# A change to a kernel

A Trainium2 kernel in Tile for eight cores. Each change is traced through the code before it is run; then its result is given, and at the end why.

## The inputs

From the reference program:

~~~python
kernel_name = 'mk_prb_d1_jaxref_r4_e408e8'
_drawn_inputs = setup_float32
def setup_float32(seed: int=0):
    np.random.seed(seed)
    _w = jnp.asarray
    def _L0_attn_setup():
        import jax, jax.numpy as jnp
        import numpy as np
        EPS = 0.0001
        key = jax.random.key(0)
        ks = jax.random.split(key, 8)
        B, S, D, N = (4, 1024, 256, 64)
        return {'tokens': jax.random.normal(ks[0], (B, S, D), dtype=jnp.float32), 'norm_w': jnp.ones((D,), dtype=jnp.float32), 'W_in': jax.random.normal(ks[1], (N, D), dtype=jnp.float32) * (1.0 / np.sqrt(D)), 'b_in': jax.random.normal(ks[2], (N,), dtype=jnp.float32) * 0.02, 'W_out': jax.random.normal(ks[3], (D, N), dtype=jnp.float32) * (1.0 / np.sqrt(N)), 'b_out': jax.random.normal(ks[4], (D,), dtype=jnp.float32) * 0.02, 'W_skip': jax.random.normal(ks[5], (D, D), dtype=jnp.float32) * (1.0 / np.sqrt(D)), 'b_skip': jax.random.normal(ks[6], (D,), dtype=jnp.float32) * 0.02, 'log_decay': jnp.zeros((N,), dtype=jnp.float32)}
    _L0_attn_in = _L0_attn_setup()
    def _L0_ffn_setup():
        import jax, jax.numpy as jnp
        import numpy as np
        B, S, H, I, E = (2, 1024, 256, 128, 8)
        key = jax.random.key(0)
        ks = jax.random.split(key, 5)
        scale_h = 1.0 / np.sqrt(H)
        scale_i = 1.0 / np.sqrt(I)
        return {'hidden_states': jax.random.normal(ks[0], (B, S, H), dtype=jnp.float32), 'gate_w': jax.random.normal(ks[1], (E, H), dtype=jnp.float32) * scale_h, 'w_gate': jax.random.normal(ks[2], (E, I, H), dtype=jnp.float32) * scale_h, 'w_up': jax.random.normal(ks[3], (E, I, H), dtype=jnp.float32) * scale_h, 'w_down': jax.random.normal(ks[4], (E, H, I), dtype=jnp.float32) * scale_i}
    _L0_ffn_in = _L0_ffn_setup()
    _d = {'L0_attn_tokens': _L0_attn_in['tokens'], 'L0_attn_norm_w': _L0_attn_in['norm_w'], 'L0_attn_W_in': _L0_attn_in['W_in'], 'L0_attn_b_in': _L0_attn_in['b_in'], 'L0_attn_W_out': _L0_attn_in['W_out'], 'L0_attn_b_out': _L0_attn_in['b_out'], 'L0_attn_W_skip': _L0_attn_in['W_skip'], 'L0_attn_b_skip': _L0_attn_in['b_skip'], 'L0_attn_log_decay': _L0_attn_in['log_decay'], 'L0_ffn_gate_w': _L0_ffn_in['gate_w'], 'L0_ffn_w_gate': _L0_ffn_in['w_gate'], 'L0_ffn_w_up': _L0_ffn_in['w_up'], 'L0_ffn_w_down': _L0_ffn_in['w_down']}
    _x0 = _d['L0_attn_tokens']
    _d['L0_attn_tokens'] = jax.random.normal(jax.random.fold_in(jax.random.key(0), 1), (2, 2048, 256), dtype=_x0.dtype)
    del _x0
    return _d
def setup_float32(seed=0):
    import zlib
    import numpy as np
    out = dict(_drawn_inputs(seed))
    spreads = {'L0_attn_norm_w': (1.0, 0.2), 'L0_attn_log_decay': (0.0, 0.485)}
    factors = {'L0_attn_b_in': 3.839, 'L0_attn_b_out': 7.522, 'L0_attn_b_skip': 7.031}
    for name, (base, spread) in spreads.items():
        noise = np.random.default_rng([zlib.crc32(name.encode()), seed]).standard_normal(out[name].shape)
        drawn = base * np.exp(spread * noise) if base else spread * noise
        out[name] = jnp.asarray(drawn.astype(out[name].dtype))
    for name, factor in factors.items():
        out[name] = (out[name] * factor).astype(out[name].dtype)
    return out
def setup_inputs():
    return {k: jnp.asarray(v).astype(jnp.bfloat16) for k, v in setup_float32(0).items()}
~~~

## The kernel

This version passes the check below.

~~~python
from concourse import bass, mybir
from concourse.replica_groups import get_cc_xor_peer_info
ET = mybir.EngineType
AF = mybir.ActivationFunctionType
ALU = mybir.AluOpType
AX = mybir.AxisListType
BF = mybir.dt.bfloat16
F32 = mybir.dt.float32
EIGHT = ("core_a", "core_b", "hbm")
E1, E2 = 1e-5, 1e-4
def input_shard_spec():
    return {
        "L0_attn_tokens": ("core_a", ("core_b", "hbm"), None),
        "L0_ffn_w_gate": (EIGHT, None, None),
        "L0_ffn_w_up": (EIGHT, None, None),
        "L0_ffn_w_down": (EIGHT, None, None),
    }
def kernel(tc, ins, outs):
    nc = tc.nc
    with (
        tc.sbuf_pool(name="sb", bufs=1) as sb,
        tc.sbuf_pool(name="wk", bufs=4) as wk,
        tc.psum_pool(name="pa", bufs=3) as pa,
        tc.psum_pool(name="pg", bufs=5) as pg,
        tc.manual_schedule(),
    ):
        body(tc, ins, outs, sb, wk, pa, pg)
def body(tc, ins, outs, sb, wk, pa, pg):
    nc = tc.nc
    V, A, P, T = nc.vector, nc.scalar, nc.gpsimd, nc.tensor
    out = outs[0]
    x = ins["L0_attn_tokens"]
    of = out[:, :, :].rearrange("b s d -> (b s) d").rearrange("(r p i) d -> i p r d", r=8, i=4)
    def tl(shape, dt, name):
        return sb.tile(shape, dt, name=name)
    def ps(shape, dt, name):
        return pg.tile(shape, dt, name=name, tag="g")
    Wg = tl([128, 8, 256], BF, "Wg")
    Wu = tl([128, 8, 256], BF, "Wu")
    Wd = tl([128, 8, 256], BF, "Wd")
    FA = tl([8, 64], BF, "FA")
    every = [tl([128, 8, 256], BF, "every%d" % i) for i in range(4)]
    mo = [tl([128, 256], BF, "mo%d" % i) for i in range(4)]
    with tc.collective(
        replica_groups=[list(range(8))],
        shared_outs=[Wg[:], Wu[:], Wd[:], FA[:]] + [e[:] for e in every],
        sems=9,
    ) as cc:
        xt = tl([128, 4, 256], BF, "xt")
        xr = x[:, :, :].rearrange("b (p i) d -> p (b i) d", i=4)
        wgn = tl([128, 256], BF, "wgn")
        wun = tl([128, 256], BF, "wun")
        wdn = tl([128, 2, 128], BF, "wdn")
        gwn = tl([8, 256], BF, "gwn")
        wsn = tl([128, 2, 256], BF, "wsn")
        win = tl([64, 256], BF, "win")
        wo2 = tl([128, 2, 128], BF, "wo2")
        nw = tl([128, 2], BF, "nw")
        bin_ = tl([128, 1], BF, "bin_")
        ld = tl([128, 1], BF, "ld")
        ldr = ins["L0_attn_log_decay"][:].rearrange("(p o) -> p o", o=1)
        row = lambda n: ins[n][:].rearrange("(o p) -> o p", o=1)
        bbc = tl([128, 2, 256], BF, "bbc")
        for dst, src in (
            (xt[:, 0:2], xr[:, 0:2]),
            (xt[:, 2:4], xr[:, 2:4]),
            (wgn[:], ins["L0_ffn_w_gate"][0]),
            (gwn[:], ins["L0_ffn_gate_w"][:, :]),
            (wun[:], ins["L0_ffn_w_up"][0]),
            (wdn[:], ins["L0_ffn_w_down"][0].rearrange("(p j) i -> p j i", j=2)),
            (nw[:], ins["L0_attn_norm_w"][:].rearrange("(c p) -> p c", c=2)),
            (win[:], ins["L0_attn_W_in"][:, :]),
            (wsn[:], ins["L0_attn_W_skip"][:, :].rearrange("(c p) d -> p c d", p=128)),
            (wo2[:, :, 0:64], ins["L0_attn_W_out"][:, :].rearrange("(c p) n -> p c n", p=128)),
        ):
            nc.sync.dma_start(out=dst, in_=src)
        ones = tl([128, 512], BF, "ones")
        V.memset(ones[:], 1.0)
        one1 = tl([128, 1], F32, "one1")
        V.memset(one1[:], 1.0)
        scr = tl([128, 1], F32, "scr")
        A.activation(scr[:], one1[:], AF.Sqrt)
        ini = tl([128, 1], F32, "ini")
        V.memset(ini[0:64, :], 1.0)
        V.memset(ini[64:128, :], 0.0)
        eps = tl([128, 2], F32, "eps")
        V.memset(eps[:, 0:1], E1)
        V.memset(eps[:, 1:2], E1 * E2)
        csel = tl([64, 9], F32, "csel")
        V.memset(csel[:], 0.0)
        d0 = tl([64, 2, 4], F32, "d0")
        V.memset(d0[:], 0.0)
        wiT = tl([128, 2, 128], BF, "wiT")
        V.memset(wiT[:], 0.0)
        V.memset(bin_[0:64, :], 0.0)
        pid = V.partition_id()
        iot = tl([128, 128], F32, "iot")
        P.iota(iot[:], pattern=[[1, 128]], base=0, channel_multiplier=-1, allow_small_or_imprecise_dtypes=True)
        ident = tl([128, 128], BF, "ident")
        V.tensor_scalar(ident[:], iot[:], 0.0, None, ALU.is_equal)
        for dst, src in (
            (bin_[64:128, :], ins["L0_attn_b_in"][:].rearrange("(p o) -> p o", o=1)),
            (ld[0:64, :], ldr),
            (ld[64:128, :], ldr),
        ):
            P.dma_start(out=dst, in_=src)
        desc = tl([128, 8], F32, "desc")
        P.iota(desc[:], pattern=[[-1, 8]], base=8, channel_multiplier=0, allow_small_or_imprecise_dtypes=True)
        warm = pa.tile([128, 512], F32, name="warm", tag="a")
        for _ in range(4):
            T.matmul(warm[:], ones[:, :128], ones[:], start=True, stop=True)
        xT = tl([128, 2, 512], BF, "xT")
        mg = tl([128, 256], BF, "mg")
        mu = tl([128, 256], BF, "mu")
        md = tl([128, 256], BF, "md")
        def idle(n):
            for _ in range(n):
                T.matmul(warm[:, 0:128], ones[:, :128], ones[:, :128], start=True, stop=True)
        def trans(dst, src, i):
            for c in range(2):
                T.transpose(dst[:, c], src[:, i, c * 128 : c * 128 + 128], ident[:])
        def bcast(k, dst, src, pat="R p f -> S p R f"):
            inc = cc.remote_dma_broadcast_einops(dst[:], src[:], remote_sem=cc.sems[k], repeat=pat)
            cc.wait_inc(cc.sems[k], inc, acquire=[dst[:]])
        def cols(i, n=1):
            return slice(i * 128, (i + n) * 128)
        for i in range(2):
            xp = ps([128, 2, 128], BF, "xp%d" % i)
            trans(xp, xt, i)
            A.copy(xT[:, :, cols(i)], xp[:])
        wpg = ps([128, 256], BF, "wpg")
        for c in range(2):
            T.transpose(wpg[:, cols(c)], wgn[:, cols(c)], ident[:])
        A.copy(mg[:], wpg[:])
        bcast(0, Wg, mg)
        xp = ps([128, 2, 2, 128], BF, "xp2")
        for i in range(2):
            trans(xp[:, :, i], xt, 2 + i)
        A.copy(xT[:, :, cols(2)], xp[:, :, 0])
        gps = ps([128, 2, 8], BF, "gps")
        for c in range(2):
            T.transpose(gps[:, c], gwn[:, cols(c)], ident[:8, :8])
        wpu = ps([128, 256], BF, "wpu")
        for c in range(2):
            T.transpose(wpu[:, cols(c)], wun[:, cols(c)], ident[:])
        wpd = pa.tile([128, 256], BF, name="wpd", tag="a")
        for j in range(2):
            T.transpose(wpd[:, cols(j)], wdn[:, j], ident[:])
        st = tl([128, 4, 6], F32, "st")
        mv = tl([128, 4, 2], F32, "mv")
        gwT = tl([128, 2, 8], BF, "gwT")
        for i in range(4):
            V.bn_stats(st[:, i], xt[:, i])
        for i in range(4):
            V.bn_aggr(mv[:, i], st[:, i])
        V.tensor_copy(gwT[:], gps[:])
        sq = tl([128, 2, 4], F32, "sq")
        rs = tl([128, 2, 4], F32, "rs")
        A.activation(sq[:, 1], mv[:, :, 1], AF.Sqrt, scale=1.0 + E2, bias=eps[:, 1:2])
        A.activation(sq[:, 0], mv[:, :, 1], AF.Sqrt, bias=eps[:, 0:1])
        A.copy(xT[:, :, cols(3)], xp[:, :, 1])
        A.activation(scr[:], one1[:], AF.Silu)
        V.tensor_copy(mu[:], wpu[:])
        bcast(1, Wu, mu)
        G1 = ps([128, 8], F32, "G1")
        L = ps([128, 4, 8], F32, "L")
        for c in range(2):
            T.matmul(G1[:], ones[:, :128], gwT[:, c], start=(c == 0), stop=(c == 1))
        for i in range(4):
            for c in range(2):
                T.matmul(L[:, i], xT[:, c, cols(i)], gwT[:, c], start=(c == 0), stop=(c == 1))
        idle(4)
        ips = ps([128, 2, 64], BF, "ips")
        for c in range(2):
            T.transpose(ips[:, c], win[:, cols(c)], ident[:64, :64])
        V.reciprocal(rs[:, 1], sq[:, 1])
        lt = tl([128, 4, 8], F32, "lt")
        V.tensor_tensor(
            lt[:],
            mv[:, :, 0].unsqueeze(2).to_broadcast([128, 4, 8]),
            G1[:].unsqueeze(1).to_broadcast([128, 4, 8]),
            ALU.mult,
        )
        x2 = tl([128, 4, 256], BF, "x2")
        x2T = tl([128, 2, 512], BF, "x2T")
        def mkx2(i):
            V.tensor_scalar(x2[:, i], xt[:, i], mv[:, i, 0:1], rs[:, 1, i : i + 1], ALU.subtract, ALU.mult)
        nms = tl([128, 4], F32, "nms")
        V.scalar_tensor_tensor(nms[:], mv[:, :, 0], -1.0, rs[:, 1], ALU.mult, ALU.mult)
        P.tensor_scalar(x2[:, 3], xt[:, 3], rs[:, 1, 3:4], nms[:, 3:4], ALU.mult, ALU.add)
        mkx2(0)
        V.reciprocal(rs[:, 0], sq[:, 0])
        V.tensor_tensor(lt[:], L[:], lt[:], ALU.subtract)
        mkx2(1)
        mx = tl([128, 4], F32, "mx")
        V.tensor_reduce(mx[:], lt[:], AX.X, ALU.max)
        mkx2(2)
        tv = tl([128, 4], F32, "tv")
        V.tensor_tensor(tv[:], mx[:], rs[:, 0], ALU.mult)
        eq = tl([128, 4, 8], F32, "eq")
        V.tensor_tensor(eq[:], lt[:], mx[:].unsqueeze(2).to_broadcast([128, 4, 8]), ALU.is_equal)
        th = tl([128, 4], F32, "th")
        A.activation(th[:], tv[:], AF.Tanh, scale=0.5)
        x2p = [ps([128, 2, 128], BF, "x2p%d" % i) for i in range(2)]
        x2q = ps([128, 2, 2, 128], BF, "x2q")
        P.tensor_copy(wo2[:, :, 64:128], wo2[:, :, 0:64])
        nwf = tl([128, 2], F32, "nwf")
        P.tensor_copy(nwf[:], nw[:])
        swp = pa.tile([128, 3, 256], BF, name="swp", tag="a")
        trans(x2p[0], x2, 0)
        trans(x2p[1], x2, 1)
        V.tensor_copy(x2T[:, :, cols(0)], x2p[0][:])
        rq = tl([128, 4], F32, "rq")
        V.scalar_tensor_tensor(rq[:], rs[:, 0], 0.5, sq[:, 1], ALU.mult, ALU.mult)
        V.tensor_copy(x2T[:, :, cols(1)], x2p[1][:])
        G = tl([128, 2, 4], BF, "G")
        V.scalar_tensor_tensor(G[:, 0], th[:], 1.0, rq[:], ALU.add, ALU.mult)
        V.tensor_tensor(eq[:], eq[:], desc[:].unsqueeze(1).to_broadcast([128, 4, 8]), ALU.mult)
        V.tensor_tensor(wiT[:, :, 64:128], ips[:], nw[:].unsqueeze(2).to_broadcast([128, 2, 64]), ALU.mult)
        V.tensor_reduce(G[:, 1], eq[:], AX.X, ALU.max)
        for i in range(2):
            trans(x2q[:, :, i], x2, 2 + i)
        A.copy(x2T[:, :, 256:512].rearrange("p c (i t) -> p c i t", i=2), x2q[:])
        A.copy(md[:].rearrange("p (h j) -> p j h", j=2), wpd[:].rearrange("p (j h) -> p j h", j=2))
        bcast(2, Wd, md)
        P.dma_start(out=bbc[:, 0], in_=row("L0_attn_b_out").to_broadcast([128, 256]))
        P.dma_start(out=bbc[:, 1], in_=row("L0_attn_b_skip").to_broadcast([128, 256]))
        rps = pa.tile([128, 512], F32, name="rps", tag="a")
        cps = ps([128, 512], F32, "cps")
        for i in range(4):
            T.matmul(rps[:, cols(i)], G[:, 0, i : i + 1].to_broadcast([128, 128]), ident[:], start=True, stop=True)
        for i in range(4):
            T.matmul(cps[:, cols(i)], G[:, 1, i : i + 1].to_broadcast([128, 128]), ident[:], start=True, stop=True)
        for c in range(2):
            for k in range(2):
                T.transpose(swp[:, c, cols(k)], wsn[:, k, cols(c)], ident[:])
        for c in range(2):
            T.transpose(swp[:, 2, cols(c)], wo2[:, c], ident[:])
        cb = tl([128, 512], BF, "cb")
        dec = tl([128, 1], F32, "dec")
        A.copy(cb[:], cps[:])
        A.activation(dec[:], ld[:], AF.Tanh, scale=0.5)
        xsT = tl([128, 2, 512], BF, "xsT")
        mask = tl([128, 8, 512], BF, "mask")
        def mkxs(i):
            s = cols(i)
            V.tensor_tensor(xsT[:, :, s], x2T[:, :, s], rps[:, s].unsqueeze(1).to_broadcast([128, 2, 128]), ALU.mult)
        def mkmask(e):
            V.tensor_scalar(mask[:, e], cb[:], float(8 - e), None, ALU.is_equal)
        mkxs(0)
        mkxs(1)
        V.tensor_scalar(dec[:], dec[:], 0.5, 0.5, ALU.mult, ALU.add)
        for e in range(4):
            mkmask(e)
        ups = ps([128, 512], F32, "ups")
        for c in range(2):
            T.matmul(ups[:], wiT[:, c], x2T[:, c], start=(c == 0), stop=(c == 1))
        uT = tl([128, 512], BF, "uT")
        A.activation(
            uT[:].rearrange("n (p i) -> n i p", i=4), ups[:].rearrange("n (i p) -> n i p", i=4), AF.Identity, bias=bin_[:]
        )
        rb = tl([128, 256], BF, "rb")
        A.copy(rb[:], rps[:, 256:512])
        S = tl([128, 512], BF, "S")
        V.tensor_tensor_scan(S[:], dec[:].to_broadcast([128, 512]), uT[:], ini[:], ALU.mult, ALU.add)
        Sr = S[:].rearrange("n (p i) -> n i p", i=4)
        for i in range(2, 4):
            P.tensor_tensor(
                xsT[:, :, cols(i)], x2T[:, :, cols(i)],
                rb[:, cols(i - 2)].unsqueeze(1).to_broadcast([128, 2, 128]), ALU.mult,
            )
        xres = tl([128, 4, 256], F32, "xres")
        bsum = tl([128, 256], F32, "bsum")
        nmr = tl([128, 4], F32, "nmr")
        r1 = tl([128, 4], F32, "r1")
        P.tensor_tensor(nmr[:], mv[:, :, 0], rs[:, 0], ALU.mult)
        P.tensor_scalar(r1[:], rs[:, 0], 1.0, None, ALU.add)
        P.tensor_scalar(nmr[:], nmr[:], -1.0, None, ALU.mult)
        accs = {}
        wsT = tl([128, 2, 256], BF, "wsT")
        def acc(t):
            return accs[t][:]
        def skip(t):
            for c in range(2):
                T.matmul(acc(t), x2T[:, c, cols(t)], wsT[:, c], start=False, stop=False)
        steps = [(t, q, 4) for t in range(4) for q in (0, 4)][:7] + [(3, 4, 2), (3, 6, 2)]
        gu, hs, sgs, us = {}, {}, {}, {}
        def up(k, part):
            t, q, n = steps[k]
            ts = slice(t * 128, t * 128 + 128)
            p_ = ps([128, n, 128], F32, part)
            W = Wg if part == "g" else Wu
            for j in range(n):
                for c in range(2):
                    T.matmul(p_[:, j], W[:, q + j, c * 128 : c * 128 + 128], xsT[:, c, ts], start=(c == 0), stop=(c == 1))
            if part == "u" and k == 8:
                us[k] = p_
                return
            r_ = wk.tile([128, n, 128], BF, name="s" + part)
            if part == "g":
                A.activation(r_[:], p_[:], AF.Silu)
                sgs[k] = r_
            else:
                A.copy(r_[:], p_[:])
                us[k] = r_
        def hmul(k):
            t, q, n = steps[k]
            ts = slice(t * 128, t * 128 + 128)
            sm = wk.tile([128, n, 128], BF, name="sm")
            V.tensor_tensor(sm[:], sgs[k][:], mask[:, q : q + n, ts], ALU.mult)
            h = wk.tile([128, n, 128], BF, name="h")
            V.tensor_tensor(h[:], us[k][:], sm[:], ALU.mult)
            hs[k] = h
        def down(k, stop=False):
            t, q, n = steps[k]
            if q == 0:
                accs[t] = pa.tile([128, 256], F32, name="acc%d" % t, tag="a")
            for j in range(n):
                T.matmul(acc(t), hs[k][:, j], Wd[:, q + j], start=(q == 0 and j == 0), stop=(stop and j == n - 1))
        woS = tl([128, 256], BF, "woS")
        def states(t, stop):
            T.matmul(acc(t), Sr[:, t], woS[:], start=False, stop=stop)
        def res(t, d=slice(0, 256)):
            V.tensor_tensor(mo[t][:, d], accs[t][:, d], xres[:, t, d], ALU.add)
        def mkres(i):
            P.tensor_scalar(xres[:, i], xt[:, i], r1[:, i : i + 1], nmr[:, i : i + 1], ALU.mult, ALU.add)
            if i == 0:
                P.tensor_tensor(bsum[:], bbc[:, 0], bbc[:, 1], ALU.add)
            P.tensor_tensor(xres[:, i], xres[:, i], bsum[:], ALU.add)
        up(0, "g")
        up(0, "u")
        up(1, "g")
        up(1, "u")
        up(2, "g")
        fps = ps([1, 64], BF, "fps")
        T.transpose(fps[:], S[64:128, 511:512], ident[64:128, 64:128])
        up(2, "u")
        for c in range(2):
            A.activation(wsT[:, c], swp[:, c], AF.Copy, scale=nwf[:, c : c + 1])
        frow = tl([1, 64], BF, "frow")
        hmul(0)
        V.tensor_copy(frow[:], fps[:])
        bcast(3, FA, frow, "R p f -> S (R p) f")
        for i in range(4):
            mkres(i)
        for e in range(4, 8):
            mkmask(e)
        hmul(1)
        down(0)
        up(3, "g")
        up(3, "u")
        A.copy(woS[64:128, :], swp[64:128, 2])
        woT = tl([64, 256], BF, "woT")
        A.copy(woT[:], swp[0:64, 2])
        hmul(2)
        V.tensor_copy(d0[:, :, 1:4], S[0:64, 511:512].unsqueeze(2).to_broadcast([64, 2, 3]))
        down(1)
        up(4, "g")
        ftp = ps([64, 8], BF, "ftp")
        T.transpose(ftp[:], FA[:], ident[:8, :8])
        up(4, "u")
        fT = tl([64, 8], F32, "fT")
        V.tensor_copy(fT[:], ftp[:])
        V.tensor_tensor_scan(csel[:, 1:9], d0[:].rearrange("p a b -> p (a b)"), fT[:], 0.0, ALU.mult, ALU.add)
        V.memset(csel[:, 4:5], 0.0)
        car = tl([64, 1], F32, "car")
        V.tensor_copy(car[:], csel[:, bass.ds(pid, 1)])
        V.tensor_scalar(woS[0:64, :], woT[:], car[:], None, ALU.mult)
        hmul(3)
        down(2)
        skip(0)
        skip(1)
        states(0, True)
        up(5, "g")
        up(5, "u")
        res(0)
        hmul(4)
        down(3)
        states(1, True)
        up(6, "g")
        up(6, "u")
        res(1)
        hmul(5)
        down(4)
        skip(2)
        down(5)
        states(2, True)
        hmul(6)
        res(2)
        for k in (7, 8):
            up(k, "g")
            up(k, "u")
        down(6)
        skip(3)
        states(3, False)
        hmul(7)
        down(7)
        hmul(8)
        down(8, True)
        res(3)
        for arm in tc.SwitchCoreId([ET.Pool, ET.SP], n=128):
            r = arm.logical % 8
            if r:
                pi = get_cc_xor_peer_info(arm.logical, r)
                for i in range(4):
                    cc.remote_dma(
                        every[i][:, r], mo[i][:], remote_sem=cc.sems[4 + i + (i == 3 and r >= 4)],
                        pid=pi.peer_pid, routing_id=pi.peer_routing_id, dma_engine_mask=pi.peer_dma_mask,
                    )
            else:
                w = [bin(get_cc_xor_peer_info(arm.logical + q, q).peer_dma_mask).count("1") for q in range(1, 8)]
                cc.wait_entry_barrier(synchronizes=[e[:] for e in every])
                for i in range(3):
                    cc.wait_inc(cc.sems[4 + i], sum(w), acquire=[every[i][:]])
                cc.wait_inc(cc.sems[7], sum(w[:3]), acquire=[every[3][:, 1:4]])
                cc.wait_inc(cc.sems[8], sum(w[3:]), acquire=[every[3][:, 4:8]])
                for i in range(3):
                    nc.sync.dma_start(out=of[i][:, 0], in_=mo[i][:])
                    nc.sync.dma_start(out=of[i][:, 1:], in_=every[i][:, 1:])
                nc.sync.dma_start(out=of[3][:, 0], in_=mo[3][:])
                nc.sync.dma_start(out=of[3][:, 1:4], in_=every[3][:, 1:4])
                nc.sync.dma_start(out=of[3][:, 4:8], in_=every[3][:, 4:8])
~~~

## The check

Each version is built for the chip and then run in the instruction-level simulator with its race detector on. The run must end, and the outputs must be finite and agree with the reference within bounds. A version can fail by a data race, a semaphore race, a deadlock, NaN or inf, wrong values, a read of memory that it has not written, or a refusal by the build. The simulator fills memory that was never written with NaN and refuses most reads of bytes that still belong to an earlier tile. Tile gives a tile its slot at its first write; tiles of one tag take their slots in the order in which the code first writes them, while other ready work may be reordered; a deadlock over slots is found when the kernel is built.

## Change 1, to the kernel above

~~~diff
--- before.py
+++ after.py
@@ -40,7 +40,7 @@
     Wd = tl([128, 8, 256], BF, "Wd")
     FA = tl([8, 64], BF, "FA")
     every = [tl([128, 8, 256], BF, "every%d" % i) for i in range(4)]
-    mo = [tl([128, 256], BF, "mo%d" % i) for i in range(4)]
+    mo = [e[:, 0] for e in every]
     with tc.collective(
         replica_groups=[list(range(8))],
         shared_outs=[Wg[:], Wu[:], Wd[:], FA[:]] + [e[:] for e in every],
@@ -68,9 +68,9 @@
             (gwn[:], ins["L0_ffn_gate_w"][:, :]),
             (wun[:], ins["L0_ffn_w_up"][0]),
             (wdn[:], ins["L0_ffn_w_down"][0].rearrange("(p j) i -> p j i", j=2)),
+            (wsn[:], ins["L0_attn_W_skip"][:, :].rearrange("(c p) d -> p c d", p=128)),
             (nw[:], ins["L0_attn_norm_w"][:].rearrange("(c p) -> p c", c=2)),
             (win[:], ins["L0_attn_W_in"][:, :]),
-            (wsn[:], ins["L0_attn_W_skip"][:, :].rearrange("(c p) d -> p c d", p=128)),
             (wo2[:, :, 0:64], ins["L0_attn_W_out"][:, :].rearrange("(c p) n -> p c n", p=128)),
         ):
             nc.sync.dma_start(out=dst, in_=src)
@@ -154,11 +154,11 @@
         for i in range(4):
             V.bn_aggr(mv[:, i], st[:, i])
         V.tensor_copy(gwT[:], gps[:])
+        V.tensor_copy(xT[:, :, cols(3)], xp[:, :, 1])
         sq = tl([128, 2, 4], F32, "sq")
         rs = tl([128, 2, 4], F32, "rs")
         A.activation(sq[:, 1], mv[:, :, 1], AF.Sqrt, scale=1.0 + E2, bias=eps[:, 1:2])
         A.activation(sq[:, 0], mv[:, :, 1], AF.Sqrt, bias=eps[:, 0:1])
-        A.copy(xT[:, :, cols(3)], xp[:, :, 1])
         A.activation(scr[:], one1[:], AF.Silu)
         V.tensor_copy(mu[:], wpu[:])
         bcast(1, Wu, mu)
@@ -169,10 +169,11 @@
         for i in range(4):
             for c in range(2):
                 T.matmul(L[:, i], xT[:, c, cols(i)], gwT[:, c], start=(c == 0), stop=(c == 1))
-        idle(4)
+        swp = pa.tile([128, 3, 256], BF, name="swp", tag="a")
+        for c in range(2):
+            for k in range(2):
+                T.transpose(swp[:, c, cols(k)], wsn[:, k, cols(c)], ident[:])
         ips = ps([128, 2, 64], BF, "ips")
-        for c in range(2):
-            T.transpose(ips[:, c], win[:, cols(c)], ident[:64, :64])
         V.reciprocal(rs[:, 1], sq[:, 1])
         lt = tl([128, 4, 8], F32, "lt")
         V.tensor_tensor(
@@ -189,14 +190,16 @@
         V.scalar_tensor_tensor(nms[:], mv[:, :, 0], -1.0, rs[:, 1], ALU.mult, ALU.mult)
         P.tensor_scalar(x2[:, 3], xt[:, 3], rs[:, 1, 3:4], nms[:, 3:4], ALU.mult, ALU.add)
         mkx2(0)
+        V.tensor_tensor(lt[:], L[:], lt[:], ALU.subtract)
         V.reciprocal(rs[:, 0], sq[:, 0])
-        V.tensor_tensor(lt[:], L[:], lt[:], ALU.subtract)
-        mkx2(1)
         mx = tl([128, 4], F32, "mx")
         V.tensor_reduce(mx[:], lt[:], AX.X, ALU.max)
-        mkx2(2)
+        mkx2(1)
         tv = tl([128, 4], F32, "tv")
         V.tensor_tensor(tv[:], mx[:], rs[:, 0], ALU.mult)
+        rq = tl([128, 4], F32, "rq")
+        V.scalar_tensor_tensor(rq[:], rs[:, 0], 0.5, sq[:, 1], ALU.mult, ALU.mult)
+        mkx2(2)
         eq = tl([128, 4, 8], F32, "eq")
         V.tensor_tensor(eq[:], lt[:], mx[:].unsqueeze(2).to_broadcast([128, 4, 8]), ALU.is_equal)
         th = tl([128, 4], F32, "th")
@@ -206,18 +209,17 @@
         P.tensor_copy(wo2[:, :, 64:128], wo2[:, :, 0:64])
         nwf = tl([128, 2], F32, "nwf")
         P.tensor_copy(nwf[:], nw[:])
-        swp = pa.tile([128, 3, 256], BF, name="swp", tag="a")
         trans(x2p[0], x2, 0)
         trans(x2p[1], x2, 1)
+        for c in range(2):
+            T.transpose(ips[:, c], win[:, cols(c)], ident[:64, :64])
         V.tensor_copy(x2T[:, :, cols(0)], x2p[0][:])
-        rq = tl([128, 4], F32, "rq")
-        V.scalar_tensor_tensor(rq[:], rs[:, 0], 0.5, sq[:, 1], ALU.mult, ALU.mult)
-        V.tensor_copy(x2T[:, :, cols(1)], x2p[1][:])
+        V.tensor_tensor(eq[:], eq[:], desc[:].unsqueeze(1).to_broadcast([128, 4, 8]), ALU.mult)
         G = tl([128, 2, 4], BF, "G")
         V.scalar_tensor_tensor(G[:, 0], th[:], 1.0, rq[:], ALU.add, ALU.mult)
-        V.tensor_tensor(eq[:], eq[:], desc[:].unsqueeze(1).to_broadcast([128, 4, 8]), ALU.mult)
+        V.tensor_copy(x2T[:, :, cols(1)], x2p[1][:])
+        V.tensor_reduce(G[:, 1], eq[:], AX.X, ALU.max)
         V.tensor_tensor(wiT[:, :, 64:128], ips[:], nw[:].unsqueeze(2).to_broadcast([128, 2, 64]), ALU.mult)
-        V.tensor_reduce(G[:, 1], eq[:], AX.X, ALU.max)
         for i in range(2):
             trans(x2q[:, :, i], x2, 2 + i)
         A.copy(x2T[:, :, 256:512].rearrange("p c (i t) -> p c i t", i=2), x2q[:])
@@ -226,14 +228,13 @@
         P.dma_start(out=bbc[:, 0], in_=row("L0_attn_b_out").to_broadcast([128, 256]))
         P.dma_start(out=bbc[:, 1], in_=row("L0_attn_b_skip").to_broadcast([128, 256]))
         rps = pa.tile([128, 512], F32, name="rps", tag="a")
+        rp0 = ps([128, 128], F32, "rp0")
         cps = ps([128, 512], F32, "cps")
-        for i in range(4):
+        T.matmul(rp0[:], G[:, 0, 0:1].to_broadcast([128, 128]), ident[:], start=True, stop=True)
+        for i in range(1, 4):
             T.matmul(rps[:, cols(i)], G[:, 0, i : i + 1].to_broadcast([128, 128]), ident[:], start=True, stop=True)
         for i in range(4):
             T.matmul(cps[:, cols(i)], G[:, 1, i : i + 1].to_broadcast([128, 128]), ident[:], start=True, stop=True)
-        for c in range(2):
-            for k in range(2):
-                T.transpose(swp[:, c, cols(k)], wsn[:, k, cols(c)], ident[:])
         for c in range(2):
             T.transpose(swp[:, 2, cols(c)], wo2[:, c], ident[:])
         cb = tl([128, 512], BF, "cb")
@@ -244,7 +245,7 @@
         mask = tl([128, 8, 512], BF, "mask")
         def mkxs(i):
             s = cols(i)
-            V.tensor_tensor(xsT[:, :, s], x2T[:, :, s], rps[:, s].unsqueeze(1).to_broadcast([128, 2, 128]), ALU.mult)
+            V.tensor_tensor(xsT[:, :, s], x2T[:, :, s], (rps[:, s] if i else rp0[:]).unsqueeze(1).to_broadcast([128, 2, 128]), ALU.mult)
         def mkmask(e):
             V.tensor_scalar(mask[:, e], cb[:], float(8 - e), None, ALU.is_equal)
         mkxs(0)
@@ -283,7 +284,7 @@
         def skip(t):
             for c in range(2):
                 T.matmul(acc(t), x2T[:, c, cols(t)], wsT[:, c], start=False, stop=False)
-        steps = [(t, q, 4) for t in range(4) for q in (0, 4)][:7] + [(3, 4, 2), (3, 6, 2)]
+        steps = [(0, 0, 4), (1, 0, 4), (0, 4, 4), (1, 4, 4), (2, 0, 4), (2, 4, 4), (3, 0, 4), (3, 4, 2), (3, 6, 2)]
         gu, hs, sgs, us = {}, {}, {}, {}
         def up(k, part):
             t, q, n = steps[k]
@@ -321,20 +322,17 @@
         def states(t, stop):
             T.matmul(acc(t), Sr[:, t], woS[:], start=False, stop=stop)
         def res(t, d=slice(0, 256)):
-            V.tensor_tensor(mo[t][:, d], accs[t][:, d], xres[:, t, d], ALU.add)
+            V.tensor_tensor(every[t][:, 0, d], accs[t][:, d], xres[:, t, d], ALU.add)
         def mkres(i):
             P.tensor_scalar(xres[:, i], xt[:, i], r1[:, i : i + 1], nmr[:, i : i + 1], ALU.mult, ALU.add)
             if i == 0:
                 P.tensor_tensor(bsum[:], bbc[:, 0], bbc[:, 1], ALU.add)
             P.tensor_tensor(xres[:, i], xres[:, i], bsum[:], ALU.add)
-        up(0, "g")
-        up(0, "u")
-        up(1, "g")
-        up(1, "u")
-        up(2, "g")
+        for k in range(3):
+            up(k, "g")
+            up(k, "u")
         fps = ps([1, 64], BF, "fps")
         T.transpose(fps[:], S[64:128, 511:512], ident[64:128, 64:128])
-        up(2, "u")
         for c in range(2):
             A.activation(wsT[:, c], swp[:, c], AF.Copy, scale=nwf[:, c : c + 1])
         frow = tl([1, 64], BF, "frow")
@@ -343,9 +341,9 @@
         bcast(3, FA, frow, "R p f -> S (R p) f")
         for i in range(4):
             mkres(i)
+        hmul(1)
         for e in range(4, 8):
             mkmask(e)
-        hmul(1)
         down(0)
         up(3, "g")
         up(3, "u")
@@ -359,6 +357,7 @@
         ftp = ps([64, 8], BF, "ftp")
         T.transpose(ftp[:], FA[:], ident[:8, :8])
         up(4, "u")
+        hmul(3)
         fT = tl([64, 8], F32, "fT")
         V.tensor_copy(fT[:], ftp[:])
         V.tensor_tensor_scan(csel[:, 1:9], d0[:].rearrange("p a b -> p (a b)"), fT[:], 0.0, ALU.mult, ALU.add)
@@ -366,7 +365,6 @@
         car = tl([64, 1], F32, "car")
         V.tensor_copy(car[:], csel[:, bass.ds(pid, 1)])
         V.tensor_scalar(woS[0:64, :], woT[:], car[:], None, ALU.mult)
-        hmul(3)
         down(2)
         skip(0)
         skip(1)
@@ -396,7 +394,9 @@
         hmul(7)
         down(7)
         hmul(8)
-        down(8, True)
+        for d in (slice(0, 128), slice(128, 256)):
+            for j in range(2):
+                T.matmul(accs[3][:, d], hs[8][:, j], Wd[:, 6 + j, d], start=False, stop=(j == 1 and d.start == 128))
         res(3)
         for arm in tc.SwitchCoreId([ET.Pool, ET.SP], n=128):
             r = arm.logical % 8
@@ -404,7 +404,7 @@
                 pi = get_cc_xor_peer_info(arm.logical, r)
                 for i in range(4):
                     cc.remote_dma(
-                        every[i][:, r], mo[i][:], remote_sem=cc.sems[4 + i + (i == 3 and r >= 4)],
+                        every[i][:, r], mo[i], remote_sem=cc.sems[4 + i + (i == 3 and r >= 4)],
                         pid=pi.peer_pid, routing_id=pi.peer_routing_id, dma_engine_mask=pi.peer_dma_mask,
                     )
             else:
@@ -415,8 +415,6 @@
                 cc.wait_inc(cc.sems[7], sum(w[:3]), acquire=[every[3][:, 1:4]])
                 cc.wait_inc(cc.sems[8], sum(w[3:]), acquire=[every[3][:, 4:8]])
                 for i in range(3):
-                    nc.sync.dma_start(out=of[i][:, 0], in_=mo[i][:])
-                    nc.sync.dma_start(out=of[i][:, 1:], in_=every[i][:, 1:])
-                nc.sync.dma_start(out=of[3][:, 0], in_=mo[3][:])
-                nc.sync.dma_start(out=of[3][:, 1:4], in_=every[3][:, 1:4])
+                    nc.sync.dma_start(out=of[i], in_=every[i][:])
+                nc.sync.dma_start(out=of[3][:, 0:4], in_=every[3][:, 0:4])
                 nc.sync.dma_start(out=of[3][:, 4:8], in_=every[3][:, 4:8])
~~~

### Trace

1. The diff, in order.
 - `mo` becomes views `e[:, 0]` of `every`; the four separate `mo` tiles go.
 - The `wsn` load moves ahead of `nw` and `win` on the SP queue.
 - `xT` columns 3 are copied from `xp[:, :, 1]` by Vector instead of Scalar.
 - `idle(4)` goes; `swp` (tag "a") is first written here; the `ips` transposes leave.
 - `lt`, `rq`, `mkx2(1)` and `mkx2(2)` are reordered on Vector.
 - `ips` transposes come after `x2p1`; the `eq`, `G`, `x2T` and `wiT` order changes.
 - New `rp0` (tag "g") holds row block 0; `rps` columns 0:128 stay unwritten.
 - `steps` interleaves t=0 and t=1; `up(2)` runs whole before `fps`; `hmul(1)` and `hmul(3)` move earlier.
 - `down(8, True)` becomes four half-width matmuls.
 - `remote_dma` reads slot 0 of `every`; output DMAs are merged.

2. Tag "a", 3 slots. The first writes go warm, wpd, swp, rps, acc0, acc1, acc2, acc3. Warm, wpd and swp take the three slots. rps needs one back: warm has no access after its four matmuls now that `idle(4)` is gone. acc0 can take wpd's slot after the `md` copy. acc1, at `down(1)`, needs rps or swp: rps is last read by `mkxs(1)` and by `A.copy(rb[:], rps[:, 256:512])`, and swp by the `woT` copy, and all are written ahead of `down(1)` and need nothing from it. acc2 at `down(4)` takes another of these. acc3 at `down(6)` takes acc0's slot after `res(0)`, which stands before `up(6)`'s consumers finish and needs no TensorE work after `states(0, True)`. No cycle.

3. Tag "g", 5 slots. The sequence is xp0, xp1, wpg, xp2, gps, wpu, G1, L, x2p0, x2p1, ips, x2q, rp0, cps, ups, up0g and on. The tile() call of ips is earlier, but its slot comes at its first write, after x2p1. Each tile surely has a slot once the one five places back and all before it are released: x2p0 waits at most for xp2 (released by the new Vector copy), x2p1 for gps (`gwT`), ips for wpu (`mu`), x2q for G1 (the first `lt`), rp0 for L (the `lt` subtraction), cps for x2p0, ups for x2p1, up0g for ips (`wiT`), up0u for x2q, up1g for rp0 (`mkxs(0)`), up1u for cps (`cb`), up2g for ups (`uT`). Every releasing line needs only TensorE work that stands earlier in that queue.

4. Later, counted the same way: up2u waits at most for up0g, fps for up0u, up3g and up3u for up1's, up4g for up2g, ftp for up2u, up4u for fps. fps is released by `V.tensor_copy(frow[:], fps[:])`, preceded on Vector by `hmul(0)` and the scan, none of which needs up4. up6u waits at most for ftp, released by `fT`. Does `hmul(3)` ahead of `fT` close a loop? It needs `up(3)` from Scalar, whose TensorE part precedes ftp. It does not.

5. Does the new Vector read of `xp[:, :, 1]` collide with Scalar's read of `xp[:, :, 0]` in the same bank? The Trainium skill's PSUM page says two engines reading one bank and quadrant at once raise a collision. Both reads are of one tile, and Tile serializes same-bank pairs of two engines within a tensor, so an order is put between them. `A.copy(xT[:, :, cols(2)], xp[:, :, 0])` is traced first and needs nothing from Vector. The bf16 read of PSUM is legal, and the output is in SBUF.

6. swp is 3·256·2 = 1536 bytes, one bank. The four early transposes fill parts 0 and 1, the later two fill part 2. The same PSUM page says that `first_mm` clears bits, not data, and that narrow transposes overwrite; thus parts 0 and 1 survive. The first reader, `wsT`, follows all six. `wsn` is written by its DMA, `wo2[:, :, 64:128]` by Pool before the last two.

7. Is `rps[:, 0:128]` read unwritten? The readers are `mkxs(0)`, now on `rp0[:]`; `mkxs(1)`, on columns 128:256; and `rb`, on 256:512. The loop `range(1, 4)` writes 128:512. Block 0 has no reader. The multiply in `mkxs(0)` takes one PSUM input.

8. Vector reorder. `rq` reads `rs[:, 0]`, whose reciprocal now follows the `lt` subtraction but precedes `tv` and `rq`; `sq[:, 1]` is older. `G[:, 0]` reads th and rq, `G[:, 1]` reads eq after the multiply by desc, and `wiT` reads ips whose transposes precede x2q. All writers precede.

9. Steps. k=0 (0,0), k=1 (1,0), k=2 (0,4), k=3 (1,4), k=4 (2,0), k=5 (2,4), k=6 (3,0), k=7 (3,4,2), k=8 (3,6,2). `hmul(1)` now precedes masks 4..7, but with q=0 it reads masks 0..3, already made. `hmul(2)`, q=4, follows masks 4..7. acc0 gets down(0) with start, down(2), skip(0), states(0). `skip(1)` finds acc1 opened by `down(1)`. down(3) completes t=1 before `states(1, True)`; down(4) opens acc2 before `skip(2)`; down(5) precedes `states(2, True)`. All eight experts reach each token block.

10. The wk tags have 4 slots. h0..h3 may be live at `hmul(3)`; h4 comes at `hmul(4)`, after `down(0)`. sg4 needs `hmul(0)`, su4 likewise, sm is freed by its own h. No wait closes on itself.

11. The final product: for each d, j=0 and j=1 multiply `hs[8][:, j]` by `Wd[:, 6 + j, d]`, [128,128] each, into disjoint halves of acc3, with start=False after a full-width start in `down(6)`. Columns 0:128 never get stop=True; the last matmul in 128:256 does. Is that harmful? By the PSUM page `last_mm` has no observable effect on hardware, and `res(3)` depends on both halves. Values are complete.

12. Slot 0 of `every`. Cores with r from 1 to 7 send `every[i][:, 0]` into slot r of the peer logical xor r, which is the group's core 0. So slot 0 of core 0 is written only by its own `res`, and no sender targets it. On a sender, source slot 0 and named destination slot r are disjoint, and the Vector write reaches the send as a tracked write of the same tile.

13. On core 0, `acquire=[every[i][:]]` spans slot 0, which now holds the local result. It comes after `res` in program order; the tracked overlap orders it after the Vector write, and the SP DMA reads `every[i][:]` after both. For i=3 the acquires are 1:4 and 4:8, and `every[3][:, 0:4]` overlaps both `res(3)` and the first acquire. Increment sums are unchanged: 7 senders per semaphore for i<3, 3 and 4 for i=3. How the arms of `SwitchCoreId` carry the Vector dependency after another arm's acquire is not printed; no printed line drops it.

14. Shapes: `of[i]` is [p, 8, 256], like `every[i][:]`; `of[3][:, 0:4]` plus `4:8` covers eight slots. Removed `mo` DMAs are covered by the wider ones.

15. Nothing found fails. The riskiest new access is the local result inside the shared, acquired `every`; the line closing it is `every[i][:, r]` under `if r:`, which keeps remote writes off slot 0, together with tile tracking of `res`. Next is the half stop flag. The forecast is a pass.

Verdict before the run: it passes the check (chance of passing: 79 in 100).

### Result

The version passed the check.

## Why change 1 passed

A near version read memory that it had not written, or went out of bounds:

~~~text
concourse.bass_interp.WorkerFailure: Worker process crashed during simulation: 1 (exit code 1), 2 (exit code 1), 3 (exit code 1), 4 (exit code 1), 5 (exit code 1), 6 (exit code 1), 7 (exit code 1), 8 (exit code 1)
Worker 1 raised RuntimeError: Attempt to read data for psum tensor ips_247 (id: 12) accessed memory that's potentially conflicting with
- wpu_203 (line 37, id: 7)
(The other workers' errors are in this exception's `raised`, and on stderr.)
~~~

From that version to this one:

~~~diff
--- before.py
+++ after.py
@@ -212,4 +212,6 @@
         trans(x2p[0], x2, 0)
         trans(x2p[1], x2, 1)
+        for c in range(2):
+            T.transpose(ips[:, c], win[:, cols(c)], ident[:64, :64])
         V.tensor_copy(x2T[:, :, cols(0)], x2p[0][:])
         V.tensor_tensor(eq[:], eq[:], desc[:].unsqueeze(1).to_broadcast([128, 4, 8]), ALU.mult)
@@ -219,6 +221,4 @@
         V.tensor_reduce(G[:, 1], eq[:], AX.X, ALU.max)
         V.tensor_tensor(wiT[:, :, 64:128], ips[:], nw[:].unsqueeze(2).to_broadcast([128, 2, 64]), ALU.mult)
-        for c in range(2):
-            T.transpose(ips[:, c], win[:, cols(c)], ident[:64, :64])
         for i in range(2):
             trans(x2q[:, :, i], x2, 2 + i)
~~~

The moved `ips` transposes are the weak place. The tile is made by `ips = ps([128, 2, 64], BF, "ips")` well before anything fills it, so only the program order of the lines, from which Tile draws its wait, ensures that `V.tensor_tensor(wiT[:, :, 64:128], ips[:], ...)` finds data. Here `T.transpose(ips[:, c], win[:, cols(c)], ident[:64, :64])` stands directly after `trans(x2p[1], x2, 1)`, before that Vector line, so the dependency is a read after a write and Tile makes Vector wait for it.

The near version held the same two lines in the opposite order. Its `wiT` multiply is traced while no write of `ips` exists, and the transposes follow. The message names the pair: the read of `ips_247` meets bytes of `wpu_203`. That agrees with the slots: tag "g" has 5, `ips` is the 11th tile first written and `wpu` the 6th, and here `ips` inherits its slot. Tracking cannot make a read wait for a write that comes later in program order.

The deciding rule is in the check's statement: a slot comes at the first write, and most reads of bytes that still belong to an earlier tile are refused. In the kernel before the change, the transposes directly after `ips` was made protected the same read.

The trace in hindsight. The forecast was right. Step 8 decided the real risk with "All writers precede", and step 3 gave the slot that the message confirms, "ips for wpu (`mu`)". But step 8's stated ground, "`wiT` reads ips whose transposes precede x2q", is too weak: in the near version they precede x2q as well and still follow the read. The order that matters is transposes before `wiT`. Step 15 ranked the shared `every` as riskiest instead. Step 13 left open how the arms carry the Vector dependency, and step 15 ranked the half stop flag next, though step 11 had answered it for the hardware; the pass settles both for the simulator only. The chip was not run.

To carry over. When a tile's first write is moved away from its tile() call, check that it still stands before every read of that tile in program order; standing before the next tile of the tag is not enough.
